# A change to a kernel

A Trainium2 kernel in raw Bass. Each change is traced through the code before it is run; then its result is given, and at the end why.

## The inputs

From the reference program:

~~~python
kernel_name = 'mk_prb_d1_jaxref_r8_ec6bf3'
_drawn_inputs = setup_inputs
def setup_inputs(seed: int=0):
    np.random.seed(seed)
    _w = jnp.asarray
    def _L0_attn_setup():
        import jax, jax.numpy as jnp
        import numpy as np
        import math
        EMB = 128
        HEADS = 16
        B, S = (2, 256)
        key = jax.random.key(seed)
        k_x, k_wq, k_bq, k_wu, k_bu = jax.random.split(key, 5)
        lim = 1.0 / math.sqrt(EMB)
        x = jax.random.normal(k_x, (B, S, EMB), dtype=jnp.float32)
        wq = jax.random.uniform(k_wq, (EMB, EMB), jnp.float32, -lim, lim)
        bq = jax.random.uniform(k_bq, (EMB,), jnp.float32, -lim, lim)
        wu = jax.random.uniform(k_wu, (EMB, EMB), jnp.float32, -lim, lim)
        bu = jax.random.uniform(k_bu, (EMB,), jnp.float32, -lim, lim)
        return {'x': x, 'wq': wq, 'bq': bq, 'wu': wu, 'bu': bu}
    _L0_attn_in = _L0_attn_setup()
    def _L0_ffn_setup():
        import jax, jax.numpy as jnp
        import numpy as np
        D_IN, D_HID = (128, 512)
        def _ternary(key, shape):
            return jax.random.randint(key, shape, -1, 2).astype(jnp.float32)
        def _tlin(x, w, s):
            return jnp.einsum('bsi,oi->bso', x, w) * s
        key = jax.random.key(seed)
        ks = jax.random.split(key, 12)
        inv = lambda fan: 1.0 / np.sqrt(fan).astype(np.float32)
        return {'x': jax.random.normal(ks[0], (4, 256, D_IN), dtype=jnp.float32), 'w1_w': _ternary(ks[1], (D_HID, D_IN)), 'w1_s': jax.random.uniform(ks[2], (D_HID,), dtype=jnp.float32) * inv(D_IN), 'w2_w': _ternary(ks[3], (D_HID, D_IN)), 'w2_s': jax.random.uniform(ks[4], (D_HID,), dtype=jnp.float32) * inv(D_IN), 'h1_w': _ternary(ks[5], (D_HID, D_HID)), 'h1_s': jax.random.uniform(ks[6], (D_HID,), dtype=jnp.float32) * inv(D_HID), 'h2_w': _ternary(ks[7], (D_HID, D_HID)), 'h2_s': jax.random.uniform(ks[8], (D_HID,), dtype=jnp.float32) * inv(D_HID), 'w3_w': _ternary(ks[9], (D_IN, D_HID)), 'w3_s': jax.random.uniform(ks[10], (D_IN,), dtype=jnp.float32) * inv(D_HID)}
    _L0_ffn_in = _L0_ffn_setup()
    _d = {'L0_attn_x': _L0_attn_in['x'], 'L0_attn_wq': _L0_attn_in['wq'], 'L0_attn_bq': _L0_attn_in['bq'], 'L0_attn_wu': _L0_attn_in['wu'], 'L0_attn_bu': _L0_attn_in['bu'], 'L0_ffn_w1_w': _L0_ffn_in['w1_w'], 'L0_ffn_w1_s': _L0_ffn_in['w1_s'], 'L0_ffn_w2_w': _L0_ffn_in['w2_w'], 'L0_ffn_w2_s': _L0_ffn_in['w2_s'], 'L0_ffn_h1_w': _L0_ffn_in['h1_w'], 'L0_ffn_h1_s': _L0_ffn_in['h1_s'], 'L0_ffn_h2_w': _L0_ffn_in['h2_w'], 'L0_ffn_h2_s': _L0_ffn_in['h2_s'], 'L0_ffn_w3_w': _L0_ffn_in['w3_w'], 'L0_ffn_w3_s': _L0_ffn_in['w3_s']}
    _x0 = _d['L0_attn_x']
    _d['L0_attn_x'] = jax.random.normal(jax.random.fold_in(jax.random.key(seed), 1), (32, 256, 128), dtype=_x0.dtype)
    del _x0
    return _d
def setup_inputs(seed=0):
    import zlib
    import numpy as np
    out = dict(_drawn_inputs(seed))
    spreads = {}
    factors = {}
    for name, (base, spread) in spreads.items():
        noise = np.random.default_rng([zlib.crc32(name.encode()), seed]).standard_normal(out[name].shape)
        drawn = base * np.exp(spread * noise) if base else spread * noise
        out[name] = jnp.asarray(drawn.astype(out[name].dtype))
    for name, factor in factors.items():
        out[name] = (out[name] * factor).astype(out[name].dtype)
    return out
~~~

## The kernel

This version passes the check below. Parts that the changes do not touch are left out, as marked.

~~~python
from contextlib import ExitStack
import numpy as np
import concourse.bass as bass
from concourse import mybir
from concourse.alu_op_type import AluOpType as ALU
F32 = mybir.dt.float32
F32R = mybir.dt.float32r
BF16 = mybir.dt.bfloat16
I32 = mybir.dt.int32
ACT = mybir.ActivationFunctionType
AX = mybir.AxisListType
BATCH, SEQ, EMB, HID = 32, 256, 128, 512
TOKENS = BATCH * SEQ
P = 128
HEADS = 16
HD = EMB // HEADS
NJ = EMB // HD
HEAD_TOK = SEQ // NJ
POS = SEQ
EPS = 1e-5
SCORE_SCALE = 1.0 / float(np.sqrt(EMB))
TT = 512
SUB = TT // P
KB = HID // P
PAIRS = TOKENS // (2 * TT)
HF_RING = 4
OPS = 3 * 2 * KB
FF_SLOTS = 3
W1, W2, H1, H2 = 0, HID, 2 * HID, (2 + KB) * HID
W3 = H2 + KB * HID
WQ = W3 + KB * P
WCOLS = WQ + P
AT = 256
NB = AT // HEAD_TOK
A_TILES = TOKENS // AT
COLG = 4
GROUPS = NB // COLG
NBUF = 4
CHUNKS = POS // P
ROWS = 6 * HD
SHIFT_AT = 96
SHIFT_PARTS = 2
PARTS_OF_KEYS, PARTS_OF_QUERIES = (0, 0, 0, 1, 1, 2), (0, 1, 2, 0, 1, 0)
PV_ROWS = 32
LOADS = ((0, 0, 1), (1, 0, 1), (2, 0, 2), (4, 1, 2)), ((0, 0, 3), (3, 0, 2), (5, 0, 1))
KEYS_LOADED, QUERIES_LOADED = 16 * len(LOADS[0]), 16 * len(LOADS[1])
def block_of(k):
    return COLG * (k % COLG) + k // COLG
def wait_alone(engine, semaphore, value, passed):
    engine.wait_ge(semaphore, value)
    engine.sem_inc(passed, 1)
def feed_forward(nc, io, mem, sem):
    ps_ff, ps_prep = mem["ps_ff"], mem["ps_prep"]
    w_hi, w_lo, h_hi, h_lo = mem["w_hi"], mem["w_lo"], mem["h_hi"], mem["h_lo"]
    hf, silu_out, y_sum = mem["hf"], mem["silu_out"], mem["y_sum"]
# ... lines 56 to 59 left out
    FREE = 2
    def slot_is_free(pe, p, j):
        before, pair = (j - FF_SLOTS, p) if j >= FF_SLOTS else (j - FF_SLOTS + 18, p - 1)
# ... lines 63 to 71 left out
    with nc.Block() as block:
        @block.sync
        def _(sp):
            def load_x(u, pair, first):
                if not first:
                    wait_alone(sp, sem["sub_normed"], 2 * SUB * pair, sem["sp_passed"])
                src = io["x"].rearrange("(n s p) e -> p n s e", p=P, s=SUB)
                if first:
                    src = src[:, u]
                else:
                    src = src[:, bass.ds(2 * pair + u, 1)].rearrange("p o s e -> p (o s) e")
                sp.dma_start(x_nat[:, u], src).then_inc(sem[f"x_loaded{u}"], 16)
            for u in range(2):
                load_x(u, 0, True)
            staged = y_sum[:, TOKENS - WCOLS:]
            for n, (name, at, blocks, cols) in enumerate((("w1", W1, 1, HID), ("w2", W2, 1, HID), ("h1", H1, KB, HID),
                                                          ("h2", H2, KB, HID), ("w3", W3, KB, P), ("wq", WQ, 1, P))):
                to = staged[:, at:at + blocks * cols].rearrange("p (b c) -> p b c", c=cols)
                sp.dma_start(to, io[name].rearrange("(b p) c -> p b c", p=P)).then_inc(sem["w_loaded"], 16)
            wait_alone(sp, sem["w_split"], 2, sem["sp_passed"])
            half = TOKENS // 2
            sp.dma_start(y_sum[:, half:], io["xT"][:, half:]).then_inc(sem["xT_loaded"], 16)
            def store_q(u, pair):
                wait_alone(sp, sem["q_third"], 2 * pair + u + 1, sem["sp_passed"])
                to = io["q_parts"][:, :, bass.ds((2 * pair + u) * TT, TT)].rearrange("c f t -> f c t")
                sp.dma_start(to, q_part[:, u]).then_inc(sem[f"q_stored{u}"], 16)
            for u in range(2):
                store_q(u, 0)
            with sp.Fori(0, PAIRS - 1) as p:
                for u in range(2):
                    load_x(u, p + 1, False)
                for u in range(2):
                    store_q(u, p + 1)
            for u in range(2):
                wait_alone(sp, sem[f"q_stored{u}"], 16 + 16 * PAIRS, sem["sp_passed"])
        @block.gpsimd
        def _(pool):
            pool.dma_start(mem["ident"][:], io["ident"]).then_inc(sem["small_loaded"], 16)
            for n, name in enumerate(("w1s", "w2s", "h1s", "h2s")):
                pool.dma_start(scales[:, n * KB:(n + 1) * KB], io[name]).then_inc(sem["small_loaded"], 16)
            pool.dma_start(scales[:, 4 * KB:4 * KB + 1], io["w3s"]).then_inc(sem["small_loaded"], 16)
            pool.dma_start(bias_q[:], io["bq"]).then_inc(sem["small_loaded"], 16)
            pool.dma_start(y_sum[:, :TOKENS // 4], io["xT"][:, :TOKENS // 4]).then_inc(sem["xT_first"], 16)
            wait_alone(pool, sem["w_split"], 2, sem["pool_passed"])
            pool.dma_start(y_sum[:, TOKENS // 4:TOKENS // 2], io["xT"][:, TOKENS // 4:TOKENS // 2]).then_inc(sem["xT_second"], 16)
            pool.memset(mem["minus_half"][:], -0.5).then_inc(sem["const_set"], 1)
            wait_alone(pool, sem["const_set"], 1, sem["pool_passed"])
            def inverse_deviation(pair):
                wait_alone(pool, sem["var_ready"], pair + 1, sem["pool_passed"])
                nc.gpsimd.tensor_tensor(rstd[:], var_eps[:], mem["minus_half"][:], ALU.pow).then_inc(sem["rstd_ready"], 1)
            def q_remainders(pair):
                for u in range(2):
                    wait_alone(pool, sem["q_first"], 2 * pair + u + 1, sem["pool_passed"])
                    nc.gpsimd.tensor_tensor(q_rest[:, u], q_full[:, u], q_part[:, u, 0], ALU.subtract).then_inc(sem["q_rest_ready"], 1)
                for u in range(2):
                    wait_alone(pool, sem["q_second"], 2 * pair + u + 1, sem["pool_passed"])
                    nc.gpsimd.tensor_tensor(q_part[:, u, 2], q_rest[:, u], q_part[:, u, 1], ALU.subtract).then_inc(sem["q_third"], 1)
            inverse_deviation(0)
            q_remainders(0)
            with pool.Fori(0, PAIRS - 1) as p:
                inverse_deviation(p + 1)
                q_remainders(p + 1)
        @block.vector
        def _(dve):
# ... lines 136 to 148 left out
            def norm_inputs(pair):
# ... lines 150 to 161 left out
                for n in range(2 * SUB):
                    u, s = n // SUB, n % SUB
                    nc.vector.tensor_scalar(xn_nat[:, u, s], x_nat[:, u, s], moments[:, n, 0:1], rstd[:, n:n + 1],
                                            ALU.subtract, ALU.mult).then_inc(sem["sub_normed"], 1)
            def lo_part(p, k, layer, u, b):
                if layer == 0:
                    dve.wait_ge(sem["gated"], FREE + 8 * p + k + 1)
                else:
                    dve.wait_ge(sem["gelu_full"], 16 + 16 * p + (k - 8) + 1)
                dve.wait_ge(sem["h_hi_done"], HF_RING + OPS * p + k + 1)
                nc.vector.tensor_tensor(h_lo[:, layer % 2, u, b], hf[:, k % HF_RING], h_hi[:, layer % 2, u, b].bitcast(F32),
                                        ALU.subtract).then_inc(sem["h_lo_done"], 1)
            def xn_low(pair):
                for u in range(2):
                    dve.wait_ge(sem["xn_hi_done"], 2 * pair + u + 1)
                    nc.vector.tensor_tensor(xn_lo[:, u], ps_prep[:, u], xn_hi[:, u].bitcast(F32), ALU.subtract).then_inc(sem["xn_lo_done"], 1)
            def pair_of_tiles(p, more):
                for u in range(2):
                    for b in range(KB):
# ... lines 181 to 183 left out
                        dve.wait_ge(sem["h_lo_done"], OPS * p + k + 1)
                        nc.vector.scalar_tensor_tensor(out=hf[:, k % HF_RING], in0=ps_ff[:, slot, 1], scalar=scales[:, KB + b:KB + b + 1],
                                                       in1=silu_out[:, k % 2], op0=ALU.mult, op1=ALU.mult).then_inc(sem["gated"], 1)
                        lo_part(p, k, 0, u, b)
                if more:
                    norm_inputs(p + 1)
                for u in range(2):
# ... lines 191 to 205 left out
            def q_seconds(pair):
                for u in range(2):
                    dve.wait_ge(sem["q_rest_ready"], 2 * pair + u + 1)
                    nc.vector.tensor_copy(q_part[:, u, 1], q_rest[:, u]).then_inc(sem["q_second"], 1)
            norm_inputs(0)
            xn_low(0)
# ... lines 212 to 220 left out
        def _(act):
            act.sem_inc(sem["gelu_full"], 16)
            act.sem_inc(sem["h_hi_done"], HF_RING)
            act.sem_inc(sem["silu_done"], FREE)
            for u in range(2):
                act.sem_inc(sem[f"q_stored{u}"], 16)
            act.wait_ge(sem["w_loaded"], 6 * 16)
            nc.scalar.activation(w_hi[:], y_sum[:, TOKENS - WCOLS:], ACT.Identity).then_inc(sem["w_hi_done"], 1)
            act.wait_ge(sem["small_loaded"], 7 * 16)
            def xn_high(pair):
                for u in range(2):
                    act.wait_ge(sem["transposed"], 2 + 2 * pair + u + 1)
                    nc.scalar.activation(xn_hi[:, u], ps_prep[:, u], ACT.Identity).then_inc(sem["xn_hi_done"], 1)
            def q_out(pair):
                for u in range(2):
                    act.wait_ge(sem["q_product"], 2 * pair + u + 1)
                    act.wait_ge(sem[f"q_stored{u}"], 16 + 16 * pair)
                    nc.scalar.activation(q_full[:, u], ps_prep[:, u], ACT.Identity, bias=bias_q[:, 0:1])
                    nc.scalar.activation(q_part[:, u, 0], ps_prep[:, u], ACT.Identity, bias=bias_q[:, 0:1]).then_inc(sem["q_first"], 1)
            def silu(p, k):
                act.wait_ge(sem["up_done"], 8 * p + k + 1)
                act.wait_ge(sem["gated"], 8 * p + k + 1)
                nc.scalar.activation(silu_out[:, k % 2], ps_ff[:, k % FF_SLOTS, 0], ACT.Silu, scale=scales[:, k % KB:k % KB + 1]).then_inc(sem["silu_done"], 1)
            def high_copy(p, k):
                act.wait_ge(sem["gated"], FREE + 8 * p + k + 1)
                nc.scalar.activation(h_hi[:, 0, k // KB, k % KB], hf[:, k % HF_RING], ACT.Identity).then_inc(sem["h_hi_done"], 1)
            def gelu(p, layer, u, b):
                k = 8 * layer + KB * u + b
                slot = 8 + (k - 8) // 2
                src = ps_ff[:, slot % FF_SLOTS, b % 2]
                s = scales[:, (1 + layer) * KB + b:(1 + layer) * KB + b + 1]
                act.wait_ge(sem["hidden_done"], 16 * p + (k - 8) + 1)
                nc.scalar.activation(h_hi[:, layer % 2, u, b], src, ACT.Gelu, scale=s).then_inc(sem["h_hi_done"], 1)
                act.wait_ge(sem["h_lo_done"], OPS * p + k + 1)
                act.wait_ge(sem["h_hi_done"], OPS * p + k + 1)
                nc.scalar.activation(hf[:, k % HF_RING], src, ACT.Gelu, scale=s).then_inc(sem["gelu_full"], 1)
            def pair_of_tiles(p, more):
                silu(p, 0)
                for k in range(1, 2 * KB):
                    silu(p, k)
                    high_copy(p, k - 1)
                high_copy(p, 2 * KB - 1)
                for u in range(2):
                    for b in range(KB):
                        gelu(p, 1, u, b)
                if more:
                    xn_high(p + 1)
                for u in range(2):
                    for b in range(KB):
                        gelu(p, 2, u, b)
                    if more and u == 0:
                        q_out(p + 1)
            xn_high(0)
            q_out(0)
            with act.Fori(0, PAIRS - 1) as p:
                pair_of_tiles(p, True)
            pair_of_tiles(PAIRS - 1, False)
        @block.tensor
        def _(pe):
# ... lines 280 to 292 left out
                        last = nc.tensor.transpose(ps_prep[:, u, s * P:(s + 1) * P], xn_nat[:, u, s], mem["ident"][:])
# ... lines 294 to 335 left out
            def pair_of_tiles(p, more, parts):
# ... lines 337 to 347 left out
                down(p, 1, parts)
            def all_pairs(parts):
                with pe.Fori(0, PAIRS - 1) as p:
                    pair_of_tiles(p, True, parts)
# ... lines 352 to 359 left out
FF_SEMS = ("sp_passed pool_passed dve_passed w_loaded w_hi_done w_split lo_max_ready lo_sum_ready flag_ready const_set small_loaded xT_first xT_second "
# ... lines 361 to 363 left out
MAX_FREE = EXP_FREE = PV_FREE = PROJ_FREE = Y_FREE = 2
SHIFT_DMAS = 16 * SHIFT_PARTS * CHUNKS
STAGE_DMAS = 16 * COLG
class Tile:
    def __init__(self, lap, at):
        self.lap, self.at = lap, at
    def __add__(self, n):
        return Tile(self.lap, self.at + n)
    def number(self):
        return self.lap * NBUF + self.at
    def laps(self, ring):
        return self.lap * (NBUF // ring) + self.at // ring
    def exists(self):
        return not isinstance(self.lap, int) or 0 <= self.number() < A_TILES
    def past(self, n):
        return not isinstance(self.lap, int) or self.number() >= n
def steps(engine, step):
    loops = (A_TILES - 5) // NBUF
    for t in range(-2, 2):
        step(Tile(0, t))
    with engine.Fori(0, loops) as lap:
        for at in range(2, 2 + NBUF):
            step(Tile(lap, at))
    for t in range(2 + NBUF * loops, A_TILES + 2):
        step(Tile(0, t))
def attention(nc, io, mem, sem):
    qk, qq, v_aug, probs = mem["qk"], mem["qq"], mem["v_aug"], mem["probs"]
    ps_max, ps_exp, ps_pv, ps_misc = mem["ps_max"], mem["ps_exp"], mem["ps_pv"], mem["ps_misc"]
    row_max, neg_max, shift_part = mem["row_max"], mem["neg_max"], mem["shift_part"]
    o_stage, o_feat, y_sum = mem["o_stage"], mem["o_feat"], mem["y_sum"]
    JC = NJ // CHUNKS
    with nc.Block() as block:
        @block.sync
        def _(sp):
            def q_rows(n, part, many):
                src = io["q_parts"][part:part + many].rearrange("c (d j) t -> (c d) j t", j=NJ)
                return src[:, :, bass.ds(n.number() * AT, AT)]
            def load_keys(n):
                if n.past(2):
                    wait_alone(sp, sem["keys_ready"], COLG * (n.number() - 1), sem["sp_passed"])
                for row, part, many in LOADS[0]:
                    sp.dma_start(mem["k_raw"][row * HD:(row + many) * HD, n.at % 2], q_rows(n, part, many)).then_inc(sem[f"k_loaded{n.at % 2}"], 16)
            def load_queries(n):
                if n.past(NBUF):
                    wait_alone(sp, sem["exp_mm"], NB * (n.number() - NBUF + 1), sem["sp_passed"])
                else:
                    wait_alone(sp, sem["zeros_set"], 2 * (n.number() + 1), sem["sp_passed"])
                for row, part, many in LOADS[1]:
                    sp.dma_start(qq[row * HD:(row + many) * HD, n.at % NBUF], q_rows(n, part, many)).then_inc(sem[f"q_loaded{n.at % NBUF}"], 16)
            def store_shift(n):
                cols = bass.ds(n.number() * AT, AT)
                wait_alone(sp, sem["shift_ready"], n.number() + 1, sem["sp_passed"])
                for c in range(CHUNKS):
                    for part in range(SHIFT_PARTS):
                        to = io["shift_rows"][part, c * JC:(c + 1) * JC, cols].rearrange("j (b t) -> b j t", t=HEAD_TOK)
                        sp.dma_start(to, shift_part[c * NB:(c + 1) * NB, n.at % 2, part].rearrange("b (j t) -> b j t", t=HEAD_TOK)
                                     ).then_inc(sem["shift_stored"], 16)
            def load_shift(n):
                cols = bass.ds(n.number() * AT, AT)
                wait_alone(sp, sem["shift_stored"], SHIFT_DMAS * (n.number() + 1), sem["sp_passed"])
                sp.dma_start(qq[SHIFT_AT:SHIFT_AT + SHIFT_PARTS, n.at % NBUF], io["shift_rows"][:, :, cols]).then_inc(sem[f"shift_set{n.at % 2}"], 16)
            def step(t):
                if (t + 3).exists():
                    load_keys(t + 3)
                if (t + 1).exists():
                    store_shift(t + 1)
                if (t + 3).exists():
                    load_queries(t + 3)
                if (t + 1).exists():
                    load_shift(t + 1)
                n = t + -2
                if n.exists():
                    wait_alone(sp, sem["y_done"], Y_FREE + n.number() + 1, sem["sp_passed"])
                    cols = bass.ds(n.number() * AT, AT)
                    sp.dma_start(io["out"][:, cols], y_sum[:, cols]).then_inc(sem["y_stored"], 16)
            load_keys(Tile(0, 0))
            load_queries(Tile(0, 0))
            sp.dma_start(mem["pick"][:], io["pick"]).then_inc(sem["b_small"], 16)
            sp.dma_start(mem["wu"][:], io["wu"]).then_inc(sem["b_small"], 16)
            sp.dma_start(mem["bias_u"][:], io["bu"]).then_inc(sem["b_small"], 16)
            steps(sp, step)
            wait_alone(sp, sem["y_stored"], 16 * A_TILES, sem["sp_passed"])
        @block.gpsimd
        def _(pool):
            def zeros_below(n):
                for i, rows in enumerate((slice(32, 64), slice(64, P))):
                    pool.memset(qq[rows, n].rearrange("p j t -> p (j t)"), 0.0).then_inc(sem["zeros_set"], 1)
                    wait_alone(pool, sem["zeros_set"], 2 * n + i + 1, sem["pool_passed"])
            zeros_below(0)
            pool.memset(v_aug[:].rearrange("p n c v -> p (n c v)"), 0.0).then_inc(sem["v_set"], 1)
            wait_alone(pool, sem["v_set"], 1, sem["pool_passed"])
            pool.memset(v_aug[:, :, :, HD:2 * HD], 1.0).then_inc(sem["v_set"], 1)
            wait_alone(pool, sem["v_set"], 2, sem["pool_passed"])
            for n in range(1, NBUF):
                zeros_below(n)
            def second_part(n):
                wait_alone(pool, sem["shift_first"], n.number() + 1, sem["pool_passed"])
                nc.gpsimd.tensor_tensor(shift_part[:, n.at % 2, 1], neg_max[:], shift_part[:, n.at % 2, 0], ALU.subtract).then_inc(sem["shift_ready"], 1)
            def write_rows(n):
                b = n.at % 2
                wait_alone(pool, sem["pv_out"], PV_FREE + GROUPS * (n.number() + 1), sem["pool_passed"])
                for c in range(COLG):
                    to = io["o_rows"][:, :, bass.ds(n.number() * AT + c * GROUPS * HEAD_TOK, GROUPS * HEAD_TOK)]
                    src = o_stage[PV_ROWS * c:PV_ROWS * c + 2 * HD, b].rearrange("p j s t -> p j (s t)")
                    pool.dma_start(to, src).then_inc(sem[f"o_written{b}"], 16)
            def read_features(n):
                b = n.at % 2
                wait_alone(pool, sem[f"o_written{b}"], STAGE_DMAS * (n.laps(2) + 1), sem["pool_passed"])
                wait_alone(pool, sem["projected"], PROJ_FREE + n.number() - 1, sem["pool_passed"])
                cols = bass.ds(n.number() * AT, AT)
                pool.dma_start(o_feat[:, b], io["o_rows"].rearrange("(w d) j t -> (d j) w t", w=2)[:, :, cols]).then_inc(sem[f"o_read{b}"], 16)
            def divide_by_sum(n):
                b = n.at % 2
                wait_alone(pool, sem["sum_inverted"], 4 * (n.number() + 1), sem["pool_passed"])
                nc.gpsimd.tensor_tensor(o_feat[:, b, 0], o_feat[:, b, 0], o_feat[:, b, 1], ALU.mult).then_inc(sem["o_normed"], 1)
            def step(t):
                if (t + 1).exists():
                    second_part(t + 1)
                if (t + -1).exists():
                    write_rows(t + -1)
                if (t + -2).exists():
                    divide_by_sum(t + -2)
                if (t + -1).exists():
                    read_features(t + -1)
            steps(pool, step)
        @block.vector
        def _(dve):
            dve.sem_inc(sem["max_done"], MAX_FREE)
            dve.sem_inc(sem["y_done"], Y_FREE)
            def ones_below(n):
                for rows in (slice(32, 64), slice(64, P)):
                    dve.memset(qk[rows, n].rearrange("p b c -> p (b c)"), 1.0).then_inc(sem["ones_set"], 1)
            ones_below(0)
            dve.wait_ge(sem["ones_set"], 2)
            def keys_in_order(n, part):
                if part == 0:
                    dve.wait_ge(sem[f"k_loaded{n.at % 2}"], KEYS_LOADED * (n.laps(2) + 1))
                    if n.past(4):
                        dve.wait_ge(sem["exp_mm"], NB * (n.number() - 3))
                bs = slice(part * NB // 4, (part + 1) * NB // 4)
                src = mem["k_raw"][:, n.at % 2].rearrange("p j (b t) -> p b j t", t=HEAD_TOK)[:, bs]
                nc.vector.tensor_copy(qk[0:ROWS, n.at % NBUF, bs].rearrange("p b (j t) -> p b j t", t=HEAD_TOK), src).then_inc(sem["keys_ready"], 1)
            for part in range(2):
                keys_in_order(Tile(0, 0), part)
            for n in range(1, NBUF):
                ones_below(n)
            dve.wait_ge(sem["ones_set"], 2 * NBUF)
            dve.wait_ge(sem["b_small"], 3 * 16)
            def step(t):
                n, old = t + 2, t + -2
                for k in range(NB):
                    if n.exists():
                        at = block_of(k)
                        dve.wait_ge(sem["max_mm"], NB * n.number() + k + 1)
                        nc.vector.tensor_reduce(out=row_max[:, n.at % 2, :, at], in_=ps_max[:, k % 2].rearrange("p (c q) -> p c q", q=POS),
                                                axis=AX.X, op=ALU.max).then_inc(sem["max_done"], 1)
                    if k in (9, 13) and (t + 3).exists():
                        keys_in_order(t + 3, (k - 9) // 4)
                    if old.exists() and 4 <= k < 8:
                        b, cols = old.at % 2, slice((k - 4) * AT // 4, (k - 3) * AT // 4)
                        if k == 4:
                            dve.wait_ge(sem[f"o_read{b}"], 16 * (old.laps(2) + 1))
                        nc.vector.reciprocal(o_feat[:, b, 1, cols], o_feat[:, b, 1, cols]).then_inc(sem["sum_inverted"], 1)
                    if old.exists() and k == 14:
                        dve.wait_ge(sem["projected"], PROJ_FREE + old.number() + 1)
                        to = y_sum[:, bass.ds(old.number() * AT, AT)]
                        nc.vector.scalar_tensor_tensor(out=to, in0=ps_misc[:, (t.at + 1) % 2, 0:AT], scalar=mem["bias_u"][:, 0:1], in1=to,
                                                       op0=ALU.add, op1=ALU.add).then_inc(sem["y_done"], 1)
            steps(dve, step)
        @block.scalar
        def _(act):
            act.sem_inc(sem["exp_done"], EXP_FREE)
            act.sem_inc(sem["pv_out"], PV_FREE)
            act.wait_ge(sem["v_set"], 2)
            act.wait_ge(sem["ones_set"], 2)
            def keys_in_order(n, part):
                if part == 2:
                    act.wait_ge(sem[f"k_loaded{n.at % 2}"], KEYS_LOADED * (n.laps(2) + 1))
                    if n.past(4):
                        act.wait_ge(sem["exp_mm"], NB * (n.number() - 3))
                bs = slice(part * NB // 4, (part + 1) * NB // 4)
                src = mem["k_raw"][:, n.at % 2].rearrange("p j (b t) -> p b j t", t=HEAD_TOK)[:, bs]
                nc.scalar.activation(qk[0:ROWS, n.at % NBUF, bs].rearrange("p b (j t) -> p b j t", t=HEAD_TOK), src, ACT.Copy).then_inc(sem["keys_ready"], 1)
            def values_out(n):
                act.wait_ge(sem["max_mm"], NB * (n.number() + 1))
                src = ps_misc[:, n.at % 2, 0:NB * CHUNKS * HD].rearrange("p (c v) -> p c v", v=HD)
                nc.scalar.activation(v_aug[:, n.at % NBUF, :, 0:HD], src, ACT.Copy).then_inc(sem["v_done"], 1)
            def shift_out(n):
                b = n.at % 2
                act.wait_ge(sem["max_turned"], n.number() + 1)
                if n.past(1):
                    act.wait_ge(sem["shift_ready"], n.number())
                if n.past(2):
                    act.wait_ge(sem["shift_stored"], SHIFT_DMAS * (n.number() - 1))
                src = ps_misc[0:CHUNKS * NB, (n.at + 0) % 2, 0:P]
                nc.scalar.activation(neg_max[:], src, ACT.Copy, scale=-1.0)
                nc.scalar.activation(shift_part[:, b, 0], src, ACT.Copy, scale=-1.0).then_inc(sem["shift_first"], 1)
            def pv_out(n, s):
                done = GROUPS * n.number() + s
                act.wait_ge(sem["pv_mm"], PV_FREE + done + 1)
                if s == 0 and n.past(2):
                    act.wait_ge(sem[f"o_written{n.at % 2}"], STAGE_DMAS * n.laps(2))
                nc.scalar.activation(o_stage[:, n.at % 2, :, s], ps_pv[:, s % 2, 0:POS].rearrange("p (j t) -> p j t", t=HEAD_TOK),
                                     ACT.Copy).then_inc(sem["pv_out"], 1)
            def step(t):
                for k in range(NB):
                    s = k // COLG
                    if t.exists():
                        act.wait_ge(sem["exp_mm"], NB * t.number() + k + 1)
                        if k % COLG == 0:
                            act.wait_ge(sem["pv_mm"], PV_FREE + GROUPS * t.number() + s - 1)
                        nc.scalar.activation(probs[:, k % (2 * COLG)], ps_exp[:, k % 2], ACT.Exp, scale=SCORE_SCALE).then_inc(sem["exp_done"], 1)
                    if k == 0 and (t + 1).exists():
                        values_out(t + 1)
                    if k == 2 and (t + 1).exists():
                        shift_out(t + 1)
                    if k in (9, 13) and (t + 3).exists():
                        keys_in_order(t + 3, 2 + (k - 9) // 4)
                    if k % COLG == COLG - 1:
                        n = t if s else t + -1
                        if n.exists():
                            pv_out(n, (s - 1) % GROUPS)
            for part in range(2, 4):
                keys_in_order(Tile(0, 0), part)
            act.wait_ge(sem["ones_set"], 2 * NBUF)
            steps(act, step)
        @block.tensor
        def _(pe):
            pe.sem_inc(sem["pv_mm"], PV_FREE)
            pe.sem_inc(sem["projected"], PROJ_FREE)
            pe.wait_ge(sem["b_small"], 3 * 16)
            def keys(n, k, c, rows):
                return qk[0:rows, n.at % NBUF, block_of(k), c * P:(c + 1) * P]
            def queries(n, k, rows):
                at = block_of(k) * HEAD_TOK
                return qq[0:rows, n.at % NBUF, :, at:at + HEAD_TOK]
            def scores(n, k, rows, bank, values=None):
                for c in range(CHUNKS):
                    if values is not None:
                        col = (CHUNKS * k + c) * HD
                        nc.tensor.matmul(values[:, col:col + HD], keys(n, k, c, SHIFT_AT), mem["pick"][:], start=True, stop=True)
                    last = nc.tensor.matmul(bank[:, c * POS:(c + 1) * POS], keys(n, k, c, rows), queries(n, k, rows), start=True, stop=True)
                return last
            def weighted_values(n, s, c):
                done = GROUPS * n.number() + s
                if c == 0:
                    pe.wait_ge(sem["exp_done"], EXP_FREE + COLG * (done + 1))
                    pe.wait_ge(sem["pv_out"], PV_FREE + done - 1)
                    if s == 0:
# ... lines 613 to 619 left out
            def step(t):
                n, old = t + 2, t + -2
                for k in range(NB):
                    s = k // COLG
                    if n.exists():
                        if k == 0:
                            if isinstance(n.lap, int) and n.number() < NBUF:
                                pe.wait_ge(sem["ones_set"], 2 * (n.number() + 1))
                            pe.wait_ge(sem["keys_ready"], COLG * (n.number() + 1))
                            pe.wait_ge(sem[f"q_loaded{n.at % NBUF}"], QUERIES_LOADED * (n.laps(NBUF) + 1))
                            if t.past(0):
                                pe.wait_ge(sem["shift_first"], t.number() + 1)
                            if t.past(3):
                                pe.wait_ge(sem["y_done"], Y_FREE + t.number() - 2)
                        pe.wait_ge(sem["max_done"], MAX_FREE + NB * n.number() + k - 1)
                        scores(n, k, SHIFT_AT, ps_max[:, k % 2], ps_misc[:, n.at % 2]).then_inc(sem["max_mm"], 1)
                    if k == 2 and (t + 1).exists():
                        pe.wait_ge(sem["max_done"], MAX_FREE + NB * (t.number() + 2))
                        pe.wait_ge(sem["v_done"], t.number() + 2)
                        nc.tensor.transpose(ps_misc[0:CHUNKS * NB, (t.at + 1) % 2, 0:P],
                                            row_max[:, (t.at + 1) % 2].rearrange("p c b -> p (c b)"), mem["ident"][:]).then_inc(sem["max_turned"], 1)
                    if t.exists():
                        if k == 0:
                            pe.wait_ge(sem[f"shift_set{t.at % 2}"], 16 * (t.laps(2) + 1))
                        pe.wait_ge(sem["exp_done"], EXP_FREE + NB * t.number() + k - 1)
                        scores(t, k, P, ps_exp[:, k % 2]).then_inc(sem["exp_mm"], 1)
                    if k == 12 and old.exists():
                        pe.wait_ge(sem["o_normed"], old.number() + 1)
                        if (t + 1).exists():
                            pe.wait_ge(sem["shift_first"], t.number() + 2)
                        pe.wait_ge(sem["y_done"], Y_FREE + old.number() - 1)
                        nc.tensor.matmul(ps_misc[:, (t.at + 1) % 2, 0:AT], mem["wu"][:], o_feat[:, old.at % 2, 0], start=True, stop=True
                                         ).then_inc(sem["projected"], 1)
                    if k % 2 == 1:
                        m = t if s else t + -1
                        if m.exists():
                            weighted_values(m, (s - 1) % GROUPS, (k % COLG) // 2)
            steps(pe, step)
B_SEMS = ("b_small ones_set zeros_set v_set k_loaded0 k_loaded1 keys_ready q_loaded0 q_loaded1 q_loaded2 q_loaded3 max_mm max_done max_turned shift_first shift_ready "
          "shift_stored shift_set0 shift_set1 exp_mm exp_done pv_mm pv_out v_done o_written0 o_written1 o_read0 o_read1 "
          "sum_inverted o_normed projected y_done y_stored").split()
INPUTS = ("x xT w1 w2 h1 h2 w3 wq wu w1s w2s h1s h2s w3s bq bu ident pick").split()
def build(nc, arrays):
    io = {n: nc.dram_tensor(f"in_{n}", arrays[f"in_{n}"].shape, mybir.dt.from_np(arrays[f"in_{n}"].dtype), kind="ExternalInput").ap()
          for n in INPUTS}
    io["out"] = nc.dram_tensor("out_T", (EMB, TOKENS), F32, kind="ExternalOutput").ap()
    io["q_parts"] = nc.dram_tensor("q_parts", (3, EMB, TOKENS), BF16, kind="Internal").ap()
    io["o_rows"] = nc.dram_tensor("o_rows", (2 * HD, NJ, TOKENS), F32, kind="Internal").ap()
    io["shift_rows"] = nc.dram_tensor("shift_rows", (SHIFT_PARTS, NJ, TOKENS), BF16, kind="Internal").ap()
    with ExitStack() as both:
        def sbuf(stack, name, shape, dtype=F32):
            mem[name] = stack.enter_context(nc.sbuf_tensor(name, shape, dtype))
        def psum(stack, name, shape):
            mem[name] = stack.enter_context(nc.psum_tensor(name, shape, F32))
        mem = {}
        sbuf(both, "y_sum", [P, TOKENS])
        sbuf(both, "ident", [P, P])
        sem = {n: both.enter_context(nc.semaphore(n)) for n in FF_SEMS + B_SEMS}
        with ExitStack() as a:
            for name, shape, dtype in (
# ... lines 680 to 688 left out
            feed_forward(nc, io, mem, sem)
        with ExitStack() as b:
            for name, shape, dtype in (
                    ("qk", [P, NBUF, NB, POS], BF16), ("k_raw", [ROWS, 2, NJ, AT], BF16), ("qq", [P, NBUF, NJ, AT], BF16), ("v_aug", [P, NBUF, NB * CHUNKS, PV_ROWS], F32),
                    ("probs", [P, 2 * COLG, CHUNKS * POS], F32), ("row_max", [P, 2, CHUNKS, NB], F32), ("neg_max", [CHUNKS * NB, P], F32),
                    ("shift_part", [CHUNKS * NB, 2, SHIFT_PARTS, P], BF16), ("o_stage", [P, 2, NJ, GROUPS, HEAD_TOK], F32),
                    ("o_feat", [P, 2, 2, AT], F32), ("wu", [P, P], F32), ("bias_u", [P, 1], F32), ("pick", [SHIFT_AT, HD], BF16)):
                sbuf(b, name, shape, dtype)
            psum(b, "ps_max", [P, 2, 512])
            psum(b, "ps_exp", [P, 2, 512])
# ... lines 699 to 701 left out
def kernel(L0_attn_x, L0_attn_wq, L0_attn_bq, L0_attn_wu, L0_attn_bu, L0_ffn_w1_w, L0_ffn_w1_s, L0_ffn_w2_w, L0_ffn_w2_s,
# ... lines 703 to 706 left out
    def laid(a):
        return np.ascontiguousarray(np.asarray(a))
    x = laid(L0_attn_x).reshape(TOKENS, EMB)
    order = np.arange(EMB).reshape(NJ, HD).T.ravel()
    pick = np.zeros((SHIFT_AT, HD), ml_dtypes.bfloat16)
    for block, part in enumerate(PARTS_OF_KEYS):
        if part not in PARTS_OF_KEYS[:block]:
            pick[block * HD + np.arange(HD), np.arange(HD)] = 1
    columns = lambda s: laid(np.asarray(s).reshape(-1, P).T)
    arrays = {
        "in_x": x, "in_xT": laid(x.T),
        "in_w1": laid(np.asarray(L0_ffn_w1_w).T), "in_w2": laid(np.asarray(L0_ffn_w2_w).T),
        "in_h1": laid(np.asarray(L0_ffn_h1_w).T), "in_h2": laid(np.asarray(L0_ffn_h2_w).T), "in_w3": laid(np.asarray(L0_ffn_w3_w).T),
        "in_wq": laid(np.asarray(L0_attn_wq)[order].T), "in_wu": laid(np.asarray(L0_attn_wu).T[order]),
        "in_w1s": columns(L0_ffn_w1_s), "in_w2s": columns(L0_ffn_w2_s), "in_h1s": columns(L0_ffn_h1_s), "in_h2s": columns(L0_ffn_h2_s),
        "in_w3s": columns(L0_ffn_w3_s), "in_bq": columns(np.asarray(L0_attn_bq)[order]), "in_bu": columns(L0_attn_bu),
        "in_ident": np.eye(P, dtype=np.float32), "in_pick": pick,
    }
    nc = bacc.Bacc("TRN2", target_bir_lowering=False, num_devices=1)
# ... lines 726 to 729 left out
~~~

## The check

Each version is built for the chip and then run in the instruction-level simulator with its race detector on. The run must end, and the outputs must be finite and agree with the reference within bounds. A version can fail by a data race, a semaphore race, a deadlock, NaN or inf, wrong values, a read of memory that it has not written, or a refusal by the build. The simulator fills memory that was never written with NaN and refuses most reads of bytes that still belong to an earlier tile. The race detector takes semaphore waits and drains, with what follows from them, as order. Queue order serves between TensorE's matmuls and transposes, except in the row-tile case below; on another engine it does not order a compute instruction's write after an earlier compute instruction's read, whatever the distance. It also counts as data races, when nothing orders them, two engines on one PSUM bank and 32-partition quadrant, reads included; two matmuls from different row tiles of one tiling mode into one bank and quadrant; and two Pool instructions in which different Q7 cores both read or both write the same 16 partitions, the cores being counted from each operand's start partition. A wait on an engine's compute instruction covers its earlier compute instructions. Most reads of SBUF or PSUM bytes last written under another tensor's name are refused, padding included.

## Change 1, to the kernel above

~~~diff
--- before.py
+++ after.py
@@ -24,6 +24,7 @@
 KB = HID // P
 PAIRS = TOKENS // (2 * TT)
 HF_RING = 4
+LAG = 3
 OPS = 3 * 2 * KB
 FF_SLOTS = 3
 W1, W2, H1, H2 = 0, HID, 2 * HID, (2 + KB) * HID
@@ -37,18 +38,42 @@
 GROUPS = NB // COLG
 NBUF = 4
 CHUNKS = POS // P
-ROWS = 6 * HD
+PARTS_OF_KEYS, PARTS_OF_QUERIES = (0, 1, 2, 0, 1, 2, 0, 1), (0, 1, 0, 1, 2, 1, 2, 0)
+ROWS = len(PARTS_OF_KEYS) * HD
 SHIFT_AT = 96
 SHIFT_PARTS = 2
-PARTS_OF_KEYS, PARTS_OF_QUERIES = (0, 0, 0, 1, 1, 2), (0, 1, 2, 0, 1, 0)
 PV_ROWS = 32
-LOADS = ((0, 0, 1), (1, 0, 1), (2, 0, 2), (4, 1, 2)), ((0, 0, 3), (3, 0, 2), (5, 0, 1))
-KEYS_LOADED, QUERIES_LOADED = 16 * len(LOADS[0]), 16 * len(LOADS[1])
+def runs(parts):
+    found = []
+    for place, part in enumerate(parts):
+        if found and part == found[-1][1] + found[-1][2]:
+            found[-1][2] += 1
+        else:
+            found.append([place, part, 1])
+    return found
+KEY_LOADS, QUERY_LOADS = runs(PARTS_OF_KEYS), runs(PARTS_OF_QUERIES)
+KEYS_LOADED, QUERIES_LOADED = 16 * len(KEY_LOADS), 16 * len(QUERY_LOADS)
 def block_of(k):
     return COLG * (k % COLG) + k // COLG
 def wait_alone(engine, semaphore, value, passed):
     engine.wait_ge(semaphore, value)
     engine.sem_inc(passed, 1)
+class Tile:
+    def __init__(self, lap, at):
+        self.lap, self.at = lap, at
+    def __add__(self, n):
+        return Tile(self.lap, self.at + n)
+    def number(self):
+        return self.lap * NBUF + self.at
+    def laps(self, ring):
+        return self.lap * (NBUF // ring) + self.at // ring
+    def exists(self):
+        return not isinstance(self.lap, int) or 0 <= self.number() < A_TILES
+    def past(self, n):
+        return not isinstance(self.lap, int) or self.number() >= n
+def q_rows(io, n, part, many):
+    src = io["q_parts"][part:part + many].rearrange("c (d j) t -> (c d) j t", j=NJ)
+    return src[:, :, bass.ds(n.number() * AT, AT)]
 def feed_forward(nc, io, mem, sem):
     ps_ff, ps_prep = mem["ps_ff"], mem["ps_prep"]
     w_hi, w_lo, h_hi, h_lo = mem["w_hi"], mem["w_lo"], mem["h_hi"], mem["h_lo"]
@@ -104,6 +129,11 @@
                     store_q(u, p + 1)
             for u in range(2):
                 wait_alone(sp, sem[f"q_stored{u}"], 16 + 16 * PAIRS, sem["sp_passed"])
+            for name in ("pick", "wu", "bias_u"):
+                sp.dma_start(mem[name][:], io[name]).then_inc(sem["b_small"], 16)
+            for n in (Tile(0, 0), Tile(0, 1)):
+                for row, part, many in KEY_LOADS:
+                    sp.dma_start(mem["k_raw"][row * HD:(row + many) * HD, n.at], q_rows(io, n, part, many)).then_inc(sem[f"k_loaded{n.at}"], 16)
         @block.gpsimd
         def _(pool):
             pool.dma_start(mem["ident"][:], io["ident"]).then_inc(sem["small_loaded"], 16)
@@ -184,7 +214,10 @@
                         dve.wait_ge(sem["h_lo_done"], OPS * p + k + 1)
                         nc.vector.scalar_tensor_tensor(out=hf[:, k % HF_RING], in0=ps_ff[:, slot, 1], scalar=scales[:, KB + b:KB + b + 1],
                                                        in1=silu_out[:, k % 2], op0=ALU.mult, op1=ALU.mult).then_inc(sem["gated"], 1)
-                        lo_part(p, k, 0, u, b)
+                        if k >= LAG:
+                            lo_part(p, k - LAG, 0, (k - LAG) // KB, (k - LAG) % KB)
+                for k in range(2 * KB - LAG, 2 * KB):
+                    lo_part(p, k, 0, k // KB, k % KB)
                 if more:
                     norm_inputs(p + 1)
                 for u in range(2):
@@ -364,19 +397,6 @@
 MAX_FREE = EXP_FREE = PV_FREE = PROJ_FREE = Y_FREE = 2
 SHIFT_DMAS = 16 * SHIFT_PARTS * CHUNKS
 STAGE_DMAS = 16 * COLG
-class Tile:
-    def __init__(self, lap, at):
-        self.lap, self.at = lap, at
-    def __add__(self, n):
-        return Tile(self.lap, self.at + n)
-    def number(self):
-        return self.lap * NBUF + self.at
-    def laps(self, ring):
-        return self.lap * (NBUF // ring) + self.at // ring
-    def exists(self):
-        return not isinstance(self.lap, int) or 0 <= self.number() < A_TILES
-    def past(self, n):
-        return not isinstance(self.lap, int) or self.number() >= n
 def steps(engine, step):
     loops = (A_TILES - 5) // NBUF
     for t in range(-2, 2):
@@ -395,21 +415,16 @@
     with nc.Block() as block:
         @block.sync
         def _(sp):
-            def q_rows(n, part, many):
-                src = io["q_parts"][part:part + many].rearrange("c (d j) t -> (c d) j t", j=NJ)
-                return src[:, :, bass.ds(n.number() * AT, AT)]
             def load_keys(n):
                 if n.past(2):
                     wait_alone(sp, sem["keys_ready"], COLG * (n.number() - 1), sem["sp_passed"])
-                for row, part, many in LOADS[0]:
-                    sp.dma_start(mem["k_raw"][row * HD:(row + many) * HD, n.at % 2], q_rows(n, part, many)).then_inc(sem[f"k_loaded{n.at % 2}"], 16)
+                for row, part, many in KEY_LOADS:
+                    sp.dma_start(mem["k_raw"][row * HD:(row + many) * HD, n.at % 2], q_rows(io, n, part, many)).then_inc(sem[f"k_loaded{n.at % 2}"], 16)
             def load_queries(n):
                 if n.past(NBUF):
                     wait_alone(sp, sem["exp_mm"], NB * (n.number() - NBUF + 1), sem["sp_passed"])
-                else:
-                    wait_alone(sp, sem["zeros_set"], 2 * (n.number() + 1), sem["sp_passed"])
-                for row, part, many in LOADS[1]:
-                    sp.dma_start(qq[row * HD:(row + many) * HD, n.at % NBUF], q_rows(n, part, many)).then_inc(sem[f"q_loaded{n.at % NBUF}"], 16)
+                for row, part, many in QUERY_LOADS:
+                    sp.dma_start(qq[row * HD:(row + many) * HD, n.at % NBUF], q_rows(io, n, part, many)).then_inc(sem[f"q_loaded{n.at % NBUF}"], 16)
             def store_shift(n):
                 cols = bass.ds(n.number() * AT, AT)
                 wait_alone(sp, sem["shift_ready"], n.number() + 1, sem["sp_passed"])
@@ -423,7 +438,7 @@
                 wait_alone(sp, sem["shift_stored"], SHIFT_DMAS * (n.number() + 1), sem["sp_passed"])
                 sp.dma_start(qq[SHIFT_AT:SHIFT_AT + SHIFT_PARTS, n.at % NBUF], io["shift_rows"][:, :, cols]).then_inc(sem[f"shift_set{n.at % 2}"], 16)
             def step(t):
-                if (t + 3).exists():
+                if (t + 3).exists() and (t + 3).past(2):
                     load_keys(t + 3)
                 if (t + 1).exists():
                     store_shift(t + 1)
@@ -436,19 +451,14 @@
                     wait_alone(sp, sem["y_done"], Y_FREE + n.number() + 1, sem["sp_passed"])
                     cols = bass.ds(n.number() * AT, AT)
                     sp.dma_start(io["out"][:, cols], y_sum[:, cols]).then_inc(sem["y_stored"], 16)
-            load_keys(Tile(0, 0))
             load_queries(Tile(0, 0))
-            sp.dma_start(mem["pick"][:], io["pick"]).then_inc(sem["b_small"], 16)
-            sp.dma_start(mem["wu"][:], io["wu"]).then_inc(sem["b_small"], 16)
-            sp.dma_start(mem["bias_u"][:], io["bu"]).then_inc(sem["b_small"], 16)
             steps(sp, step)
             wait_alone(sp, sem["y_stored"], 16 * A_TILES, sem["sp_passed"])
         @block.gpsimd
         def _(pool):
             def zeros_below(n):
-                for i, rows in enumerate((slice(32, 64), slice(64, P))):
-                    pool.memset(qq[rows, n].rearrange("p j t -> p (j t)"), 0.0).then_inc(sem["zeros_set"], 1)
-                    wait_alone(pool, sem["zeros_set"], 2 * n + i + 1, sem["pool_passed"])
+                pool.memset(qq[ROWS:P, n].rearrange("p j t -> p (j t)"), 0.0).then_inc(sem["zeros_set"], 1)
+                wait_alone(pool, sem["zeros_set"], n + 1, sem["pool_passed"])
             zeros_below(0)
             pool.memset(v_aug[:].rearrange("p n c v -> p (n c v)"), 0.0).then_inc(sem["v_set"], 1)
             wait_alone(pool, sem["v_set"], 1, sem["pool_passed"])
@@ -491,10 +501,9 @@
             dve.sem_inc(sem["max_done"], MAX_FREE)
             dve.sem_inc(sem["y_done"], Y_FREE)
             def ones_below(n):
-                for rows in (slice(32, 64), slice(64, P)):
-                    dve.memset(qk[rows, n].rearrange("p b c -> p (b c)"), 1.0).then_inc(sem["ones_set"], 1)
+                dve.memset(qk[ROWS:P, n].rearrange("p b c -> p (b c)"), 1.0).then_inc(sem["ones_set"], 1)
             ones_below(0)
-            dve.wait_ge(sem["ones_set"], 2)
+            dve.wait_ge(sem["b_small"], 3 * 16)
             def keys_in_order(n, part):
                 if part == 0:
                     dve.wait_ge(sem[f"k_loaded{n.at % 2}"], KEYS_LOADED * (n.laps(2) + 1))
@@ -505,12 +514,10 @@
                 nc.vector.tensor_copy(qk[0:ROWS, n.at % NBUF, bs].rearrange("p b (j t) -> p b j t", t=HEAD_TOK), src).then_inc(sem["keys_ready"], 1)
             for part in range(2):
                 keys_in_order(Tile(0, 0), part)
-            for n in range(1, NBUF):
-                ones_below(n)
-            dve.wait_ge(sem["ones_set"], 2 * NBUF)
-            dve.wait_ge(sem["b_small"], 3 * 16)
             def step(t):
                 n, old = t + 2, t + -2
+                if not (t + 3).past(NBUF):
+                    ones_below((t + 3).number())
                 for k in range(NB):
                     if n.exists():
                         at = block_of(k)
@@ -535,7 +542,6 @@
             act.sem_inc(sem["exp_done"], EXP_FREE)
             act.sem_inc(sem["pv_out"], PV_FREE)
             act.wait_ge(sem["v_set"], 2)
-            act.wait_ge(sem["ones_set"], 2)
             def keys_in_order(n, part):
                 if part == 2:
                     act.wait_ge(sem[f"k_loaded{n.at % 2}"], KEYS_LOADED * (n.laps(2) + 1))
@@ -585,7 +591,6 @@
                             pv_out(n, (s - 1) % GROUPS)
             for part in range(2, 4):
                 keys_in_order(Tile(0, 0), part)
-            act.wait_ge(sem["ones_set"], 2 * NBUF)
             steps(act, step)
         @block.tensor
         def _(pe):
@@ -623,8 +628,9 @@
                     s = k // COLG
                     if n.exists():
                         if k == 0:
-                            if isinstance(n.lap, int) and n.number() < NBUF:
-                                pe.wait_ge(sem["ones_set"], 2 * (n.number() + 1))
+                            if not n.past(NBUF):
+                                pe.wait_ge(sem["ones_set"], n.number() + 1)
+                                pe.wait_ge(sem["zeros_set"], n.number() + 1)
                             pe.wait_ge(sem["keys_ready"], COLG * (n.number() + 1))
                             pe.wait_ge(sem[f"q_loaded{n.at % NBUF}"], QUERIES_LOADED * (n.laps(NBUF) + 1))
                             if t.past(0):
@@ -658,7 +664,7 @@
 B_SEMS = ("b_small ones_set zeros_set v_set k_loaded0 k_loaded1 keys_ready q_loaded0 q_loaded1 q_loaded2 q_loaded3 max_mm max_done max_turned shift_first shift_ready "
           "shift_stored shift_set0 shift_set1 exp_mm exp_done pv_mm pv_out v_done o_written0 o_written1 o_read0 o_read1 "
           "sum_inverted o_normed projected y_done y_stored").split()
-INPUTS = ("x xT w1 w2 h1 h2 w3 wq wu w1s w2s h1s h2s w3s bq bu ident pick").split()
+INPUTS = ("x xT w1 w2 h1 h2 w3 wq wu w1s w2s h1s h2s w3s bq bias_u ident pick").split()
 def build(nc, arrays):
     io = {n: nc.dram_tensor(f"in_{n}", arrays[f"in_{n}"].shape, mybir.dt.from_np(arrays[f"in_{n}"].dtype), kind="ExternalInput").ap()
           for n in INPUTS}
@@ -673,7 +679,9 @@
             mem[name] = stack.enter_context(nc.psum_tensor(name, shape, F32))
         mem = {}
         sbuf(both, "y_sum", [P, TOKENS])
-        sbuf(both, "ident", [P, P])
+        for name, shape, dtype in (("ident", [P, P], F32), ("k_raw", [ROWS, 2, NJ, AT], BF16), ("wu", [P, P], F32), ("bias_u", [P, 1], F32),
+                                   ("pick", [SHIFT_AT, HD], BF16)):
+            sbuf(both, name, shape, dtype)
         sem = {n: both.enter_context(nc.semaphore(n)) for n in FF_SEMS + B_SEMS}
         with ExitStack() as a:
             for name, shape, dtype in (
@@ -689,10 +697,10 @@
             feed_forward(nc, io, mem, sem)
         with ExitStack() as b:
             for name, shape, dtype in (
-                    ("qk", [P, NBUF, NB, POS], BF16), ("k_raw", [ROWS, 2, NJ, AT], BF16), ("qq", [P, NBUF, NJ, AT], BF16), ("v_aug", [P, NBUF, NB * CHUNKS, PV_ROWS], F32),
+                    ("qk", [P, NBUF, NB, POS], BF16), ("qq", [P, NBUF, NJ, AT], BF16), ("v_aug", [P, NBUF, NB * CHUNKS, PV_ROWS], F32),
                     ("probs", [P, 2 * COLG, CHUNKS * POS], F32), ("row_max", [P, 2, CHUNKS, NB], F32), ("neg_max", [CHUNKS * NB, P], F32),
                     ("shift_part", [CHUNKS * NB, 2, SHIFT_PARTS, P], BF16), ("o_stage", [P, 2, NJ, GROUPS, HEAD_TOK], F32),
-                    ("o_feat", [P, 2, 2, AT], F32), ("wu", [P, P], F32), ("bias_u", [P, 1], F32), ("pick", [SHIFT_AT, HD], BF16)):
+                    ("o_feat", [P, 2, 2, AT], F32),):
                 sbuf(b, name, shape, dtype)
             psum(b, "ps_max", [P, 2, 512])
             psum(b, "ps_exp", [P, 2, 512])
@@ -719,7 +727,7 @@
         "in_h1": laid(np.asarray(L0_ffn_h1_w).T), "in_h2": laid(np.asarray(L0_ffn_h2_w).T), "in_w3": laid(np.asarray(L0_ffn_w3_w).T),
         "in_wq": laid(np.asarray(L0_attn_wq)[order].T), "in_wu": laid(np.asarray(L0_attn_wu).T[order]),
         "in_w1s": columns(L0_ffn_w1_s), "in_w2s": columns(L0_ffn_w2_s), "in_h1s": columns(L0_ffn_h1_s), "in_h2s": columns(L0_ffn_h2_s),
-        "in_w3s": columns(L0_ffn_w3_s), "in_bq": columns(np.asarray(L0_attn_bq)[order]), "in_bu": columns(L0_attn_bu),
+        "in_w3s": columns(L0_ffn_w3_s), "in_bq": columns(np.asarray(L0_attn_bq)[order]), "in_bias_u": columns(L0_attn_bu),
         "in_ident": np.eye(P, dtype=np.float32), "in_pick": pick,
     }
     nc = bacc.Bacc("TRN2", target_bir_lowering=False, num_devices=1)
~~~

### Trace

1. The diff in order.
 - `LAG = 3` is new and is used by DVE's `lo_part`.
 - The part tuples go from 6 to 8 blocks, so `ROWS` goes from 48 to 64. `runs` derives the load lists that `LOADS` spelled out.
 - `Tile` moves up. `q_rows` becomes a module function taking `io`.
 - SP's feed-forward program ends with loads of `pick`, `wu`, `bias_u` and of tiles 0 and 1 into `k_raw`.
 - DVE delays layer 0's `lo_part` by three gates.
 - In attention, `load_queries` loses its `zeros_set` wait. `load_keys` skips tiles 0 and 1, and the small loads leave.
 - `zeros_below` and `ones_below` become one memset on `ROWS:P`. ones 1..3 move into DVE's steps. ACT's two `ones_set` waits and DVE's two go; DVE's `b_small` wait moves up; PE waits on `ones_set` and `zeros_set` at n+1.
 - Input `bu` is renamed `bias_u`. `k_raw`, `wu`, `bias_u` and `pick` move to the outer stack.

2. Parts and runs. `runs((0,1,2,0,1,2,0,1))` gives [0,0,3], [3,0,3], [6,0,2]: 3 loads, `KEYS_LOADED` 48. The queries (0,1,0,1,2,1,2,0) give [0,0,2], [2,0,3], [5,1,2], [7,0,1]: 4 loads, `QUERIES_LOADED` 64. Both cover 8 blocks of 8 rows, rows 0..63, so no row of `k_raw` or of `qq[0:64]` stays unwritten. The products are 00, 11, 20, 01, 12, 21, 02, 10: the six old ones (00, 01, 02, 10, 11, 20) plus 12 and 21, none twice. `pick` sets ones at blocks 0, 1 and 2, the first places of parts 0, 1 and 2, so values still sum each part once.

3. Rows 64..127. The max product uses rows 0..95: rows 64..95 are key ones times query zeros, which is 0. The exp product adds rows 96 and 97, shift times ones, then zeros. Memset operands start at partition 64 and span 64; unit row step, bf16, legal on DVE and Pool.

4. Does the `lo_part` lag overrun the hf ring? Gate k writes `hf[k % 4]`, last read by `high_copy(k-4)` and `lo_part(k-4)`. It waits `h_lo_done >= OPS*p + k + 1`. The start increment of `h_lo_done` lies in left-out lines; `gelu` waits for the same value before the same ring write, and `h_hi_done` starts at `HF_RING`, which matches a start of 4. For p=0, k=4 the value 5 then means `lo_part(0)` is done. It was issued after gate 3, since k=3 >= LAG gives k-LAG=0. k=7: `lo_part(3)`, issued after gate 6. So the wait is always met by an earlier instruction, with no spare slot. `lo_part(k-4)` itself waited for `h_hi_done` of that k, which covers ACT's read.

5. Does the lag make a cycle? `lo_part(0)` after gate 3 needs `high_copy(0)`, which ACT does after `silu(1)`; `silu(1)` needs the start `FREE` of `gated` and `up_done`. `lo_part(4)` after gate 7 needs `high_copy(4)`, after `silu(5)`, which needs gate 3. The trailing `lo_part(5..7)` need `high_copy(7)`, after `silu(7)`, which needs gate 5. No ACT step in this stretch waits on `h_lo_done`. On PE, the order in `pair_of_tiles` is left out; slots 0..7 are ups and 8..15 hidden layers, and `slot_is_free` ties j to j-3, which fits all ups first. `lo_part` remains in k order, so a count on `h_lo_done` means the same indices.

6. Later reuse. `gelu` k=8 writes `hf[0]` after `h_lo_done >= 9`, that is `lo_part(4)`; k=11 needs `lo_part(7)`, issued before `norm_inputs(p+1)`. Middle pair p=3, k=0: value 73, 69 operations done, index 20 of pair 2, earlier on the same queue. Writes of `h_lo[:, 0]` only move later, so the distance to PE's old reads grows.

7. Early key loads. SP waits `q_stored0` and `q_stored1` to 16+16*PAIRS, full counts, so q_parts in DRAM has landed before the reads. `k_raw` now has its own bytes in the outer stack, not shared with a feed-forward tensor. The transfers may cross into the second block; readers wait `k_loaded0 >= 48` and `k_loaded1 >= 48`, full counts, as the Trainium skill's DMA page requires. `step(-2)` skips tile 1 by `past(2)`; `step(-1)` loads tile 2 after `keys_ready >= 4`, all four DVE and ACT copies of tile 0. No two tiles' increments to one semaphore overlap.

8. `pick`, `wu`, `bias_u`: PE and DVE both wait `b_small >= 48` before use. The input rename is matched in `INPUTS`, `arrays` and `mem[name]`/`io[name]`; no printed use of `io["bu"]` remains.

9. Does dropping `zeros_set` in `load_queries` race? It writes `qq[0:64]`, the zeros go to `qq[64:128]`: disjoint. `load_shift(0)` writes rows 96 and 97 and must follow the zeros. PE waits `zeros_set >= 1` before tile 0's max product; max_mm, max_done, max_turned, shift_first, shift_ready and SP's `store_shift` follow. The chain holds for n=1..3 with n+1; Pool also finishes all four memsets before `second_part`. The barrier between the blocks is not in printed lines, but the old `load_keys(Tile(0, 0))` also started without a wait in reused space, so the block exit orders the engines; q_parts stores are additionally waited for.

10. Pool cores. The memset of `qq[64:128]` maps cores from partition 64, while the `v_aug` memset maps from 0, so different cores write the same partitions. `wait_alone(... n + 1 ...)` after each memset orders them, and the two `v_set` waits do so around `v_aug`.

11. ones. `ones_below(0)` precedes the steps; t=-2, -1, 0 do tiles 1, 2, 3; at t=1 and in loops `past` is true. PE needs 1 at t=-2, 2 at t=-1, 3 at t=0, 4 at t=1: each is issued at least one step earlier on DVE, before the reductions PE depends on, so no cycle. DVE and ACT key copies write rows 0..63 only, so their dropped waits protected an overlap (rows 32..47) that is gone.

12. Space in feed-forward. Growth is 16384 + 512 + 4 + 16 B per partition. The allocation list is left out. Shapes inferred from use: y_sum 32768, ident 512, the four x buffers 16384, weights 2×23040, h 2×32768, hf 8192, silu 4096, q buffers 14336, plus 16916 new: 204820 B with small vectors extra. Usable space is about 212992 B (the Trainium skill's SBUF page), some 8 KB spare. A weak close, since hidden shapes could differ. Attention's own sum is unchanged in total.

13. Weighing. No fault was found. The riskiest access is gate k overwriting `hf[k % 4]` with LAG 3, closed by the `h_lo_done` wait and the preceding `lo_part(k-4)`; next comes the unseen space total in feed-forward. The forecast is that the version passes.

Verdict before the run: it passes the check (chance of passing: 84 in 100).

### Result

The version failed with a semaphore race.

~~~text
SemaphoreRace: SP (I-2494) waits for semaphore $146 keys_ready >= 4, which can be met by DVE (I-3254) (incremented it to 1), DVE (I-3255) (incremented it to 2), Activation (I-3983) (incremented it to 3), Activation (I-3984) (incremented it to 4) and also by Activation (I-3983) (incremented it to 3), Activation (I-3984) (incremented it to 4), Activation (I-3986) (incremented it to 5), Activation (I-3987) (incremented it to 6): on hardware the wait may pass after either.
~~~

## Trying a fix

The message: SP's `keys_ready >= 4`, the wait of `load_keys` for tile 2, can be met by two DVE and two Activation increments for tile 0, or by Activation's four alone: I-3983 and I-3984 for tile 0, I-3986 and I-3987 for tile 1. Tile 1's keys are now loaded early, and ACT reaches their copies at k = 9 and 13 of step -2 with no wait on another engine. Formerly `act.wait_ge(sem["ones_set"], 2 * NBUF)` before the steps followed DVE's tile 0 copies in DVE's queue. Its removal set off the race; PE's first wait is exposed likewise. With one `keys_ready` count for both engines, ACT must follow DVE's tile 0 copies before copying tile 1. A wait for `COLG` on `keys_ready` there supplies this directly; restoring the old count cannot, since `ones_set` now ends at 4, inside the steps.

~~~diff
--- before.py
+++ after.py
@@ -592,4 +592,5 @@
             for part in range(2, 4):
                 keys_in_order(Tile(0, 0), part)
+            act.wait_ge(sem["keys_ready"], COLG)
             steps(act, step)
         @block.tensor
~~~

ACT's tile 1 increments now follow all four of tile 0. DVE's tile 1 copies follow `max_mm`, hence PE's own `keys_ready >= 4`. From step -1 on, `max_turned` or `exp_mm` puts ACT behind PE's wait for the previous tile, so later counts hold. No cycle appears, because DVE's first copies need only early loads. The risk left is a hidden second fault, such as the lag against left-out lines; the space total was evidently accepted by the build. Chance of passing: 87 in 100.

The patched version passed the check.

The run confirms that the one added wait ends the reported race and that no second fault shows; the patched version was not run on a chip. The patch cures the fault, and PE's first wait with it. ACT's tile 1 copies can no longer start before DVE's tile 0 copies end. "no wait on another engine" leaves out `k_loaded1`, which waits for SP's DMAs. The wait could also stand in `keys_in_order`, for tile 1.

## Why change 1 failed

A count is safe against an increment that it did not count when that increment is ordered after the wait, or after the increments that the wait counted. The check applies this rule. ACT's tile 1 increments were ordered after neither.

In the passing kernel DVE issued `ones_below(1..3)` after its tile 0 copies, so ACT's wait for 8 covered them.

A chip can be harmed (not run): SP may overwrite `k_raw` slot 0 while DVE still reads tile 0, and PE's wait for 4 may pass before DVE has written its half of `qk`. The engines are independent processors, as the Trainium skill's page "Trainium Architecture — The Big Picture" says.

The trace in hindsight. Step 11 went wrong. It said of the removed waits that they "protected an overlap (rows 32..47) that is gone", judging them only by the bytes of the memsets and not by what else their counts covered.

Step 7 had already assumed the conclusion: "`keys_ready >= 4`, all four DVE and ACT copies of tile 0". It never asked which four increments could make 4. Its closing sentence, "No two tiles' increments to one semaphore overlap", holds for `k_loaded0` and `k_loaded1` but not for `keys_ready`. Running ACT's `step(-2)` by hand shows it: no `exp_mm` wait, no `values_out`, no `shift_out`. DVE, by contrast, still has `ones_below(0)` and the `b_small` wait before its tile 0 copies.

The recounted numbers hold: the runs and load counts, the `lo_part` ring, the `ones_set` values and the 204820 B sum. The patched version keeps the lag and the added allocations and passes, so step 13's two worries were not the fault.

To carry over. When a change removes a wait, list everything the waited-for increment also covered on that engine; then, for each semaphore that more than one engine increments, check whether one engine can run ahead so that its later increments stand in for those that the count meant from another. Such an increment is safe when it is ordered after the wait or after the increments that the wait counted.
